# A change to a kernel

A Trainium2 kernel in raw Bass. Each change is traced through the code before it is run; then its result is given, and at the end why.

## The inputs

From the reference program:

~~~python
kernel_name = 'mk_cond_seq_d4_seqx_r4_70ffb0'
~~~

The reference program's inputs, by name, type and shape:

~~~text
x: float32 [8, 512, 256]
cond_1024: float32 [8, 256]
condB_cfgscale: float32 [8]
L0_cond_wi: float32 [256, 256]
L0_cond_ni: float32 [256]
L0_cond_wf: float32 [256, 256]
L0_cond_nf: float32 [256]
L0_cond_wg: float32 [256, 256]
L0_cond_ng: float32 [256]
L0_cond_wo: float32 [256, 256]
L0_cond_no_: float32 [256]
L0_cond_gn: float32 [256]
L0_cond_wm1: float32 [2048, 256]
L0_cond_nm1: float32 [256]
L0_cond_wm2: float32 [256, 1024]
L0_cond_nm2: float32 [1024]
L0_cond_wa0: float32 [256, 256]
L0_cond_na0: float32 [256]
L0_cond_wa1: float32 [1792, 256]
L0_cond_na1: float32 [256]
L0_cond_wa2: float32 [256, 896]
L0_cond_na2: float32 [896]
L0_cond_wa3: float32 [1536, 256]
L0_cond_ba3: float32 [1536]
L0_cond_na3: float32 [256]
L0_cond_wr: float32 [1536]
L0_cond_wa4: float32 [1536, 1536]
L0_cond_ba4: float32 [1536]
L0_cond_na4: float32 [1536]
L1_cond_norm_in_w: float32 [256]
L1_cond_pre_w: float32 [256, 256]
L1_cond_harm_w: float32 [256, 16]
L1_cond_harm_b: float32 [256]
L1_cond_style_w: float32 [256, 256]
L1_cond_merge_w: float32 [256, 512]
L1_cond_merge_b: float32 [256]
L1_cond_ffn_w1: float32 [1024, 256]
L1_cond_ffn_b1: float32 [1024]
L1_cond_ffn_w2: float32 [256, 1024]
L1_cond_ffn_b2: float32 [256]
L1_cond_norm_out_w: float32 [256]
L2_cond_norm1_g: float32 [256]
L2_cond_norm1_b: float32 [256]
L2_cond_Wq: float32 [256, 256]
L2_cond_Wk: float32 [256, 256]
L2_cond_Wv: float32 [256, 256]
L2_cond_Wo: float32 [256, 256]
L2_cond_norm2_g: float32 [256]
L2_cond_norm2_b: float32 [256]
L2_cond_W1: float32 [256, 1024]
L2_cond_W2: float32 [1024, 256]
L2_cond_ada_W: float32 [256, 1536]
L2_cond_ada_b: float32 [1536]
L3_cond_Wm: float32 [256, 1536]
L3_cond_bm: float32 [1536]
L3_cond_Lam_re: float32 [64]
L3_cond_Lam_im: float32 [64]
L3_cond_B_re: float32 [64, 256]
L3_cond_B_im: float32 [64, 256]
L3_cond_C_re: float32 [256, 64]
L3_cond_C_im: float32 [256, 64]
L3_cond_D_diag: float32 [256]
L3_cond_log_step: float32 [64]
L3_cond_Wc: float32 [256, 512]
L3_cond_bc: float32 [512]
L3_cond_W1: float32 [256, 1024]
L3_cond_b1: float32 [1024]
L3_cond_W2: float32 [1024, 256]
L3_cond_b2: float32 [256]
~~~

## The kernel

This version passes the check below. Parts that the changes do not touch are left out, as marked.

~~~python
from contextlib import ExitStack
import concourse.bass as bass
from concourse import mybir
P = 128
ALU = mybir.AluOpType
ACT = mybir.ActivationFunctionType
AX = mybir.AxisListType
F32 = mybir.dt.float32
BF16 = mybir.dt.bfloat16
B, L, D = 8, 512, 256
T = L // P
KD = D // P
FF = 4 * D
KF = FF // P
ADA_H = 64 * ((int(D * 4.0 * 2 / 3) + 255) // 64)
OUT6 = 6 * D
ROUND = 12582912.0
class Signal:
    def __init__(self, nc, name, per=T, step=1, primed=0):
        self.sem = nc.alloc_semaphore(name)
        self.per, self.step, self.primed = per, step, primed
    def at(self, b, n):
        return b * (self.per * self.step) + (n + self.primed) * self.step
class Chain:
    def __init__(self, eng, sem, b=0, per=0):
        self.eng, self.sem, self.b, self.per, self.n = eng, sem, b, per, 0
    def link(self, instruction):
        self.n += 1
        instruction.then_inc(self.sem, 1)
        self.eng.wait_ge(self.sem, self.b * self.per + self.n if self.per else self.n)
    def close(self):
        assert self.n == self.per, (self.n, self.per)
class Small:
    def __init__(self, tile):
        self.tile, self.used = tile, 0
    def __call__(self, *shape):
        n = 1
        for d in shape:
            n *= d
        part = self.tile[:, self.used:self.used + n]
        self.used += n
        assert self.used <= self.tile.shape[1], self.used
        if len(shape) == 2:
            part = part.rearrange("p (a b) -> p a b", a=shape[0])
        return part
def tok(t):
    return slice(t * P, (t + 1) * P)
def tile_of(b, t):
    return bass.ds(b * (T * D) + t * D, D)
def mm(nc, out, pairs, **kw):
    for i, (w, m) in enumerate(pairs):
        last = nc.tensor.matmul(out, w, m, start=(i == 0), stop=(i == len(pairs) - 1), **kw)
    return last
def turn(nc, out, in_, ident):
    return nc.tensor.matmul(out, in_, ident, is_transpose=True, start=True, stop=True)
def row_of(v):
    return v.rearrange("(a n) -> a n", a=1)
COND_W = [("wa0", KD, D), ("wa1", KD, 2 * ADA_H), ("wa2", ADA_H // P, D), ("wa3", KD, OUT6), ("wa4", OUT6 // P, OUT6)]
MAIN_W = [("wi", KD, D), ("wf", KD, D), ("wg", KD, D), ("wo", KD, D), ("wm1", KD, 2 * FF), ("wm2", KF, D)]
K6 = OUT6 // P
KA = ADA_H // P
PIECE = OUT6
LOAD4 = 2
COND_N = ("na0", "na1", "na2", "na3", "na4")
VECTORS = (("na0", KD), ("na1", KD), ("na2", KA), ("na3", KD), ("na4", K6), ("wr", K6), ("ba3", K6))
WM1 = len(COND_W) + 4
BY_DVE = (0, 1, 2, 3)
def pieces_of(i):
    _, k, n = (COND_W + MAIN_W)[i]
    return [(a, min(a + PIECE, k * n)) for a in range(0, k * n, PIECE)]
def piece_number(i, j):
    return sum(len(pieces_of(q)) for q in range(i)) + j
def sign_number(i, j):
    return sum(len(pieces_of(q)) for q in range(len(BY_DVE), i)) + j
def setup(nc, io, main, mean, ident, mod0, arena_a, arena_b, arena_c, x_res, x_loaded):
    groups = COND_W + MAIN_W
    with ExitStack() as ctx:
        def sb(name, shape, dt=F32):
            return ctx.enter_context(nc.sbuf_tensor("su_" + name, shape, dt))
        def ps(name, shape):
            return ctx.enter_context(nc.psum_tensor("su_" + name, shape, F32))
        def sem(name):
            return nc.alloc_semaphore("su_" + name)
        size = [k * n for _, k, n in groups]
        raw4, raw_main = sb("raw4", [P, size[4]]), arena_b
        first4, tern, at = arena_c[:, 0:PIECE].bitcast(BF16), [], size[2]
# ... lines 87 to 89 left out
        raw, at = {2: arena_a[:, 0:size[2]], 4: raw4[:]}, 0
# ... lines 91 to 93 left out
        at = 0
# ... lines 95 to 98 left out
        def codes(i, a, z):
            if i == 4:
                return first4[:, a:z] if a < 2 * PIECE else raw4[:, a - 2 * PIECE:a - PIECE].bitcast(BF16)[:, 0:PIECE]
            return (tern[i] if i < 4 else main[i - 5])[:, a:z]
# ... lines 103 to 116 left out
        def col(name):
            a = 0
            for other, k in VECTORS:
                if other == name:
                    return cols[:, a:a + k].rearrange("p (k a) -> p k a", a=1).to_broadcast([P, k, B])
                a += k
        def by_k(tile, k):
            return tile[:, 0:k * B].rearrange("p (k b) -> p k b", k=k)
        def over_k(tile, k):
            return tile[:, 0:k * B].rearrange("p (k b) -> p b k", k=k)
        def every(tile, k):
            return tile[:, 0:B].rearrange("p (a b) -> p a b", a=1).to_broadcast([P, k, B])
# ... lines 129 to 145 left out
        with nc.Block() as block:
            @block.sync
            def _(sp):
                def weight(i):
                    name, k, _ = groups[i]
                    sp.dma_start(raw[i].rearrange("p (k n) -> p k n", k=k), io["L0_cond_" + name].rearrange("(k p) n -> p k n", p=P)).then_inc(loaded[i], 16)
# ... lines 152 to 185 left out
                def absolute(i, first, end):
                    nonlocal done
                    if i != 4:
                        act.wait_ge(loaded[i], 16)
                    for j in range(first, end):
                        a, z = pieces_of(i)[j]
                        if i == 4 and j % LOAD4 == 0:
                            act.wait_ge(loaded4[j // LOAD4], 16)
                        if done:
                            act.wait_ge(abs_summed, done)
                        ac.activation(junk[:, 0:z - a], raw[i][:, a:z], ACT.Abs, accum_out=parts[:, i, j:j + 1]).then_inc(abs_summed, 1)
                        done += 1
                def sign(i):
                    for j, (a, z) in enumerate(pieces_of(i)):
                        act.wait_ge(rounded, piece_number(i, j) + 1)
                        if i == 4 and j >= 2:
                            act.wait_ge(signed, sign_number(i, j - 2) + 1)
                        ac.activation(codes(i, a, z), raw[i][:, a:z], ACT.Sign, bias=back[:]).then_inc(signed, 1)
# ... lines 204 to 222 left out
                def total(i, many=1):
                    if many == 1:
                        pe.wait_ge(asum_ready, i + 1 if i < 5 else i - 3)
                        source = asum[:, i:i + 1]
                    else:
                        pe.wait_ge(abs_summed, piece_number(5, 0) + many)
                        source = parts[:, i:i + many, 0]
                    if i:
                        pe.wait_ge(mean_ready, i if i <= 5 else i - 3)
                    nc.tensor.matmul(ps_total[:, i:i + many], ones[:], source, start=True, stop=True).then_inc(total_ready, 1)
                def squares(n):
                    pe.wait_ge(sqk_ready, n + 1)
                    nc.tensor.matmul(ps_sum[0:B, 0:1], sqk[:], ones[:, 0:1], start=True, stop=True).then_inc(summed, 1)
                def largest(i):
                    pe.wait_ge(pmax_ready, i + 1)
                    turn(nc, ps_max[0:B, 0:P], pmax[:], ident[:]).then_inc(max_turned, 1)
                def spread(n, many):
                    pe.wait_ge(diag_ready, n + 1)
                    nc.tensor.matmul(ps_all[:, 0:many * B], ones[0:B, :], diag[:, 0:many * B], start=True, stop=True).then_inc(all_ready, 1)
                def product(i):
                    k, n = groups[i][1], groups[i][2]
                    pe.wait_ge(q_ready, i + 1)
                    pe.wait_ge(clipped_ready, piece_number(i + 1, 0))
                    if i == 0:
                        pe.wait_ge(cols_ready, 1)
                    for c in range(n // P):
                        last = mm(nc, ps_t[:, c * B:(c + 1) * B], [(tern[i][:, m * n + c * P:m * n + (c + 1) * P], q[:, m * B:(m + 1) * B]) for m in range(k)])
                    last.then_inc(y_ready, 1)
# ... lines 251 to 294 left out
            def _(dve):
                V = nc.vector
# ... lines 297 to 309 left out
                def absolute(i, j):
                    a, z = pieces_of(i)[j]
                    if j == 0:
                        dve.wait_ge(loaded[i], 16)
                    V.tensor_reduce(parts[:, i, j:j + 1], raw[i][:, a:z], AX.X, ALU.add, apply_absolute_value=True).then_inc(abs_summed_v, 1)
                def whole(i, j):
                    a, z = pieces_of(i)[j]
                    V.tensor_scalar(raw[i][:, a:z], raw[i][:, a:z], inv[:, i:i + 1], ROUND, ALU.mult, ALU.add).then_inc(rounded, 1)
                def low(i, j):
                    a, z = pieces_of(i)[j]
                    dve.wait_ge(rounded, piece_number(i, j) + 1)
                    V.tensor_scalar(codes(i, a, z), raw[i][:, a:z], ROUND, 1.0, ALU.subtract, ALU.min).then_inc(lowered, 1)
                def clipped(i, j):
                    a, z = pieces_of(i)[j]
                    dve.wait_ge(lowered, piece_number(i, j) + 1)
                    V.tensor_scalar(codes(i, a, z), codes(i, a, z), -1.0, None, ALU.max).then_inc(clipped_ready, 1)
                def ternary(i, first, end):
                    for j in range(first, end):
                        whole(i, j)
                        if j > first:
                            clipped(i, j - 1)
                        low(i, j)
                    clipped(i, end - 1)
                def squared(k, n):
                    V.tensor_tensor(sq[:, 0:k * B], h[:, 0:k * B], h[:, 0:k * B], ALU.mult).then_inc(sq_ready, 1)
                    dve.wait_ge(sq_ready, n + 1)
                    V.tensor_reduce(sqk[:], over_k(sq, k), AX.X, ALU.add).then_inc(sqk_ready, 1)
                def mean_square(k, n, eps):
                    dve.wait_ge(summed, n + 1)
                    V.tensor_scalar(ms[:], ps_sum[0:B, 0:1], 1.0 / (k * P), eps, ALU.mult, ALU.add).then_inc(ms_ready, 1)
                def front(i, n):
                    k = width[i]
                    squared(k, n)
                    V.tensor_tensor(by_k(xn, k), by_k(h, k), col(COND_N[i]), ALU.mult).then_inc(xn_ready, 1)
                    mean_square(k, n, 1e-8)
                    dve.wait_ge(xn_ready, i + 1)
                    V.tensor_reduce(pmax[:], over_k(xn, k), AX.X, ALU.max, apply_absolute_value=True).then_inc(pmax_ready, 1)
                def peak(i):
                    dve.wait_ge(max_turned, i + 1)
                    V.tensor_reduce(top[:], ps_max[0:B, 0:P], AX.X, ALU.max).then_inc(top_ready, 1)
# ... lines 350 to 365 left out
                def quantised(i, n):
                    k = width[i]
                    step = Chain(dve, qv_step, i, 2)
                    dve.wait_ge(all_ready, n + 1)
                    step.link(V.tensor_tensor(by_k(qv, k), by_k(xn, k), every(ps_all, k), ALU.mult))
                    step.link(V.tensor_scalar(qv[:, 0:k * B], qv[:, 0:k * B], ROUND, None, ALU.add))
                    V.tensor_scalar(q[:, 0:k * B], qv[:, 0:k * B], ROUND, None, ALU.subtract).then_inc(q_ready, 1)
                    step.close()
                    if i < 4:
                        V.tensor_copy(out5[:], ps_all[:, B:2 * B]).then_inc(out5_ready, 1)
                def taken(i):
                    k = groups[i][2] // P
                    dve.wait_ge(out5_ready, i + 1)
                    dve.wait_ge(y_ready, i + 1)
                    V.tensor_tensor(by_k(h, k), by_k(ps_t, k), every(out5, k), ALU.mult).then_inc(h_ready, 1)
                    dve.wait_ge(h_ready, i + 1)
# ... lines 382 to 462 left out
POOL_TILES = (0, 2)
SP_TURN = (
    ("load_gate", 0, -108), ("load_norm", 0, -106), ("mods", 0, -108), ("load_style", 0, -110), ("load_mlp", 0, -108), ("mods", 1, -108))
POOL_TURN = (
# ... lines 467 to 471 left out
ACT_TURN = (
# ... lines 473 to 483 left out
PE_TURN = (
# ... lines 485 to 494 left out
DVE_TURN = (
# ... lines 496 to 506 left out
SP_BESIDE = ((("dup", 0, 0), ("dup", 1, 0)), (("nkeep", 0, 0), ("nkeep", 1, 0)))
POOL_BESIDE = {
# ... lines 509 to 512 left out
ACT_BESIDE = {
# ... lines 514 to 524 left out
PE_BESIDE = {
# ... lines 526 to 557 left out
DVE_BESIDE = {
# ... lines 559 to 571 left out
H_AT, XW_AT = 0, T * FF
ARENA_A = T * FF + T * 3 * D
S5_AT = 3 * KD * D + KD * D + KD * FF + KF * D + 2 * T * D // 16
GU_AT, XT_AT, HT_AT = 0, KF * L, KF * L + KD * L
Z_AT = HT_AT + KD * L
Z2_AT = Z_AT + KD * (L + 3)
G_AT = Z2_AT + KD * (L + 2)
ARENA_B = G_AT + KD * L
MX_AT, MX2_AT, TH_AT, SG_AT = 0, T * D, 2 * T * D, 3 * T * D
ARENA_C = 4 * T * D
NS = 64
TWO_PI = 6.283185307179586
TWO_PI_HI = 6.28125
DOUBLINGS = L.bit_length() - 1
W_IN_AT, W_OUT_AT, COS_AT, SIN_AT = 0, D, 2 * D, 2 * D + L
DECAY_AT = 2 * D + 2 * L
PREP3 = DECAY_AT + 2
B2_AT, B1_AT = DECAY_AT + 2, DECAY_AT + 2 + D
GATE_AT = KD * FF + KF * D
def view(arena, at, *shape):
    n = 1
    for d in shape:
        n *= d
    part = arena[:, at:at + n]
    if len(shape) == 2:
        return part.rearrange("p (a b) -> p a b", a=shape[0])
    if len(shape) == 3:
        return part.rearrange("p (a b c) -> p a b c", a=shape[0], b=shape[1])
    return part
def attention_weights(arena):
    at, out = 0, {}
    for name, k, n in (("qkv", KD, 3 * D), ("o", KD, D), ("1", KD, FF), ("2", KF, D), ("cos", T, D // 16), ("sin", T, D // 16)):
        out[name] = view(arena, at, k, n)
        at += k * n
    assert at <= ARENA_A
    return out
def steps(table):
    first, last = min(-a for _, _, a in table), B + max(-a for _, _, a in table)
    for b in range(first, last):
        for stage, n, ahead in table:
            if 0 <= b + ahead < B:
                yield stage, n, b + ahead
def layers01(nc, io, w, mean, ident, mod0, style1, mods, mod2, mod3, skip3, prep3, arena_a, arena_b, arena_c, x_res, x_loaded, psum, att):
    H2 = io["c_harmonics"].shape[0]
    with ExitStack() as ctx:
        def sb(name, shape, dt=F32):
            return ctx.enter_context(nc.sbuf_tensor("l0_" + name, shape, dt))
        def sem(name):
            return nc.alloc_semaphore("l0_" + name)
        def sig(name, per=T, step=1):
            return Signal(nc, "l0_" + name, per, step)
# ... lines 623 to 660 left out
        at = 2304 + 2 * KD * OUT6
# ... lines 662 to 703 left out
        base_ready, merged, merge_ready, ssq4_ready, rstd4_ready, yn_ready = (
            sig("base_ready"), sig("merged"), sig("merge_ready"), sig("ssq4_ready"), sig("rstd4_ready", 1), sig("yn_ready"))
        turned4, hT_ready, f1_ready, gu_ready, f2_ready, x3_ready = (
            sig("turned4", KD), sig("hT_ready", KD), sig("f1_ready", KF), sig("gu_ready", KF), sig("f2_ready"), sig("x3_ready"))
        dve_step, pool_step = sem("dve_step"), sem("pool_step")
        small_loaded, weights_loaded, harm_halved, harm_done, tanh_ready = (
# ... lines 710 to 719 left out
        def x_tile(e, t):
            return x_res[:, (e * T + t) * D:(e * T + t + 1) * D]
        def two_banks(a):
            return psum[:, a:a + 2, :].rearrange("p a b -> p (a b)")
        def o_bank(t):
            return (2, 1, 0, 2)[t]
        with nc.Block() as block:
# ... lines 727 to 819 left out
                def root(out, sums, scale, eps, source, signal):
                    step.link(gp.tensor_scalar(sums, source, scale, eps, ALU.mult, ALU.add))
                    gp.tensor_tensor(out, sums, half[:, 0:T], ALU.pow).then_inc(signal.sem, 1)
# ... lines 823 to 981 left out
            def _(act):
                ac = nc.scalar
                def squares(e, t, source, out, done, scratch):
                    if t:
                        act.wait_ge(done.sem, done.at(e, t))
                    ac.activation(scratch[:], source, ACT.Square, accum_out=out[:, t:t + 1]).then_inc(done.sem, 1)
                for stage, t, e in steps(ACT_TURN):
# ... lines 989 to 1107 left out
                    elif stage == "gelu":
                        act.wait_ge(f1_ready.sem, f1_ready.at(e, t + 1))
                        if e:
                            act.wait_ge(f2_ready.sem, f2_ready.at(e - 1, T))
                        ac.activation(gu[:, t, :], psum[:, 6 + t % 2, :], ACT.Gelu, bias=b_f1[:, t:t + 1]).then_inc(gu_ready.sem, 1)
                    att.act(act, ACT_BESIDE.get((stage, t, e), ()))
            @block.tensor
            def _(pe):
                for stage, t, e in steps(PE_TURN):
# ... lines 1117 to 1208 left out
                        if e:
                            continue
                        source, cond, width, at = (w_ada, cT, 6 * KD, 0) if t == 0 else (w_m, condT, 6 * KD, 6 * KD)
                        if t == 0:
                            pe.wait_ge(ada_loaded, 16 * 8)
                            pe.wait_ge(cT_ready, 1)
                            pe.wait_ge(tanh_ready, KD)
                        else:
                            pe.wait_ge(wm_loaded, 16 * 6)
                            pe.wait_ge(rows_ready, 1)
                        for j in range(width):
                            mm(nc, psum[:, 7, (at + j) * B:(at + j + 1) * B], [(source[:, k, tok(j)], cond[:, k, :]) for k in range(KD)])
                        for j in range(2 * KD if t else 0):
                            mm(nc, psum[:, 7, (at + width + j) * B:(at + width + j + 1) * B], [(w_c[:, k, tok(j)], cond[:, k, :]) for k in range(KD)])
                        for i in range(2):
                            last = mm(nc, psum[0:B, 6, i * D:(i + 1) * D], [(cond[:, k, :], source[:, k, (3 * i + 2) * D:(3 * i + 3) * D]) for k in range(KD)])
                        last.then_inc(mods_done, 1)
                    elif stage == "s5p":
                        if e < B - 1:
                            continue
                        pe.wait_ge(bb_ready, 2)
                        for k in range(KD):
                            last = turn(nc, psum[:, 2, tok(k)], bb[:, tok(k)], ident[:])
                        last.then_inc(bb_turned, 1)
                        turn(nc, psum[0:2 * KD * B, 2, tok(KD)], skip_cols.rearrange("p a b -> p (a b)"), ident[:]).then_inc(bb_turned, 1)
                    elif stage == "turn":
                        pe.wait_ge(xn_ready.sem, xn_ready.at(e, T))
                        if t:
                            pe.wait_ge(xT_ready.sem, xT_ready.at(e, t))
                        elif e:
                            pe.wait_ge(hT_ready.sem, hT_ready.at(e - 1, KD))
                        else:
                            pe.wait_ge(row_ready, 1)
                        for i in range(T):
                            last = turn(nc, psum[:, 3, tok(i)], xn[:, i, tok(t)], ident[:])
                        last.then_inc(turned3.sem, 1)
                    elif stage == "pre":
                        pe.wait_ge(xT_ready.sem, xT_ready.at(e, KD))
                        if t:
                            pe.wait_ge(zc_ready.sem, zc_ready.at(e, t))
                        elif e == 0:
                            pe.wait_ge(weights_scaled, 2)
                        mm(nc, psum[:, 3, :], [(w_pre[:, k, tok(t)], xT[:, k, :]) for k in range(KD)]).then_inc(z_ready.sem, 1)
                    elif stage == "dots":
                        pe.wait_ge(gsq_ready.sem, gsq_ready.at(e, KD))
                        for i in range(T):
                            mm(nc, psum[:, 3, i:i + 1], [(g[:, k, tok(i)], styleT[:, k, e:e + 1]) for k in range(KD)])
                        for i in range(T):
                            last = mm(nc, psum[:, 3, T + i:T + i + 1], [(gsq[:, k, tok(i)], one[:]) for k in range(KD)])
                        last.then_inc(dots_ready.sem, 1)
                    elif stage == "merge":
                        if t:
                            pe.wait_ge(merge_ready.sem, merge_ready.at(e, t))
                        else:
                            pe.wait_ge(dots_taken.sem, dots_taken.at(e, 1))
                        mm(nc, psum[:, 3, 0:D], [(xT[:, k, tok(t)], w_merge[:, k, :]) for k in range(KD)])
                        mm(nc, psum[:, 3, D:2 * D], [(g[:, k, tok(t)], w_merge[:, KD + k, :]) for k in range(KD)]).then_inc(merged.sem, 1)
                    elif stage == "turn2":
                        pe.wait_ge(yn_ready.sem, yn_ready.at(e, T))
                        if t:
                            pe.wait_ge(hT_ready.sem, hT_ready.at(e, t))
                        for i in range(T):
                            last = turn(nc, psum[:, 3, tok(i)], y[:, i, tok(t)], ident[:])
                        last.then_inc(turned4.sem, 1)
                    elif stage == "f1":
                        if t >= 2:
                            pe.wait_ge(gu_ready.sem, gu_ready.at(e, t - 1))
                        else:
                            pe.wait_ge(hT_ready.sem, hT_ready.at(e, KD))
                            if e:
                                pe.wait_ge(x3_ready.sem, x3_ready.at(e - 1, 3 + t))
                            else:
                                pe.wait_ge(weights_scaled, 2 * KD)
                                pe.wait_ge(rows_ready, 2)
                        mm(nc, psum[:, 6 + t % 2, :], [(w_f1[:, k, tok(t)], hT[:, k, :]) for k in range(KD)]).then_inc(f1_ready.sem, 1)
                    elif stage == "f2":
                        i = t // 2
                        if t == 0:
                            pe.wait_ge(gu_ready.sem, gu_ready.at(e, KF))
                        elif t % 2 == 0 and i >= 2:
                            pe.wait_ge(x3_ready.sem, x3_ready.at(e, i - 1))
                        for f in range(t % 2 * T, t % 2 * T + T):
                            last = pe.matmul(psum[:, 6 + i % 2, 0:D], gu[:, f, tok(i)], w_f2[:, f, :], start=(f == 0), stop=(f == KF - 1))
                        if t % 2:
                            last.then_inc(f2_ready.sem, 1)
                    if (stage, t, e) == ("pre", 1, B - 1):
                        pe.wait_ge(x2_ready.sem, x2_ready.at(e, T))
                        pe.wait_ge(front_loaded, 16 * 5)
                    att.pe(pe, PE_BESIDE.get((stage, t, e), ()))
            @block.vector
            def _(dve):
                V = nc.vector
                step = Chain(dve, dve_step)
                def scales(amax, root, deq, qs, weight_mean, done):
                    step.link(V.tensor_tensor(deq[:], amax[:], root[:], ALU.mult))
                    step.link(V.tensor_scalar(deq[:], deq[:], 1e-5, 1.0 / 127.0, ALU.max, ALU.mult))
                    step.link(V.reciprocal(qs[:], deq[:]))
                    V.tensor_scalar(deq[:], deq[:], weight_mean, None, ALU.mult)
                    V.tensor_tensor(qs[:], qs[:], root[:], ALU.mult).then_inc(done.sem, 1)
                dve.wait_ge(x_loaded, 16)
                step.link(V.tensor_scalar(mean["ifg"][:, :, 1], mean["ifg"][:, :, 1], 0.5, None, ALU.mult))
                for stage, t, e in steps(DVE_TURN):
                    if stage == "stats":
                        if e:
                            dve.wait_ge(rstd_ready.sem, rstd_ready.at(e - 1, 1))
                        if t == 0:
                            for i in range(T):
                                last = V.bn_stats(bn[:, i, :], x_tile(e, i))
                            last.then_inc(bn_ready.sem, 1)
                        else:
                            dve.wait_ge(bn_ready.sem, bn_ready.at(e, 1))
                            for i in range(T):
                                V.bn_aggr(mv[:, i, :], bn[:, i, :]).then_inc(stats.sem, 1)
                    elif stage == "xw":
                        if e == 0 and t == 0:
                            dve.wait_ge(ifg_loaded, 16 * 3)
                        dve.wait_ge(mx_ready.sem, mx_ready.at(e, t + 1))
                        if e:
                            dve.wait_ge(turned.sem, turned.at(e - 1, t + 1))
                        V.tensor_tensor(xw[:, t, :, :], mx[:, t:t + 1, :].to_broadcast([P, 3, D]), n_ifg[:], ALU.mult).then_inc(xw_ready.sem, 1)
                    elif stage == "amax":
                        dve.wait_ge(xw_ready.sem, xw_ready.at(e, t + 1))
                        if e:
                            dve.wait_ge(qs_ready.sem, qs_ready.at(e - 1, 1))
                        V.tensor_reduce(amax[:, t, :], xw[:, t, :, :], AX.X, ALU.max, apply_absolute_value=True).then_inc(amax_ready.sem, 1)
                    elif stage == "qs":
                        dve.wait_ge(amax_ready.sem, amax_ready.at(e, T))
                        dve.wait_ge(rms_ready.sem, rms_ready.at(e, 1))
                        roots = rms[:].rearrange("p (t a) -> p t a", a=1).to_broadcast([P, T, 3])
                        step.link(V.tensor_tensor(deq[:], amax[:], roots, ALU.mult))
                        step.link(V.tensor_scalar(deq[:], deq[:], 1e-5, 1.0 / 127.0, ALU.max, ALU.mult))
                        step.link(V.reciprocal(qs[e % 2][:], deq[:]))
                        V.tensor_tensor(deqw[e % 2][:], deq[:], mean["ifg"].to_broadcast([P, T, 3]), ALU.mult)
                        V.tensor_tensor(qs[e % 2][:], qs[e % 2][:], roots, ALU.mult).then_inc(qs_ready.sem, 1)
                    elif stage == "qT":
                        dve.wait_ge(turned.sem, turned.at(e, t + 1))
                        if e or t >= 2:
                            dve.wait_ge(y_ready.sem, y_ready.at(e, t - 1))
                        V.tensor_scalar(qT[:, t % 2, :, :].rearrange("p a n -> p (a n)"), two_banks(0)[:, 0:3 * D], ROUND, None,
                                        ALU.subtract).then_inc(qT_ready.sem, 1)
                    elif stage == "niv":
                        dve.wait_ge(th_ready.sem, th_ready.at(e, t + 1))
                        V.scalar_tensor_tensor(out=si[:, t, :], in0=th[:, t, :], scalar=1.0, in1=si[:, t, :],
                                               op0=ALU.subtract, op1=ALU.mult).then_inc(niv_ready.sem, 1)
                    elif stage == "scan":
                        dve.wait_ge(fi_ready.sem, fi_ready.at(e, T))
                        for k in range(KD):
                            last = V.tensor_tensor_scan(oT[:, k, :], fT[:, k, :], iT[:, k, :], 0.0, ALU.mult, ALU.add)
                        last.then_inc(scanned.sem, 1)
                    elif stage == "u":
                        dve.wait_ge(ssqo_ready.sem, ssqo_ready.at(e, t + 1))
                        dve.wait_ge(sgn_ready.sem, sgn_ready.at(e, t + 1))
                        V.tensor_tensor(u[:, t, :], psum[:, o_bank(t), 0:D], sg[:, t, :], ALU.mult).then_inc(u_ready.sem, 1)
                    elif stage == "amaxo":
                        dve.wait_ge(xo_ready.sem, xo_ready.at(e, T))
                        V.tensor_reduce(amaxo[:], xo[:], AX.X, ALU.max, apply_absolute_value=True).then_inc(amaxo_ready.sem, 1)
# ... lines 1365 to 1472 left out
                        def all_batches(a, k):
                            return a.rearrange("p (k a) -> p k a", a=1).to_broadcast([P, k, B])
# ... lines 1475 to 1561 left out
HEADS, HD = 16, D // 16
SROWS = 6 * HD
MROWS = 3
HGROUP = 4
NG = HEADS // HGROUP
UNITS = HEADS * T
BLOCK = 2 * HD
VSTEP = HD + 1
PRE = 3 * HD
Q_ROWS = ((0, 0, 48), (48, 16, 16), (64, 0, 32))
K_ROWS = ((0, 0, 32), (32, 16, 16), (48, 0, 48))
COPIES = 2 * (len(Q_ROWS) + len(K_ROWS))
TURN = (
# ... lines 1575 to 1600 left out
TAIL = (
# ... lines 1602 to 1606 left out
def attention_order(b):
    return [(stage, n, b + ahead) for stage, n, ahead in (TAIL if b == B else TURN) if 0 <= b + ahead < B]
class Attention:
    def __init__(self, rest, sync, pool, act, pe, dve, next_loads):
        self.rest, self.sync, self.pool, self.act, self.pe, self.dve, self.next_loads = rest, sync, pool, act, pe, dve, next_loads
FRONT_TILES = (
# ... lines 1613 to 1615 left out
FRONT_BYTES = 49888
def front_tiles(nc):
    with ExitStack() as ctx:
        return {name: ctx.enter_context(nc.sbuf_tensor("l2_" + name, list(shape), dt)) for name, shape, dt in FRONT_TILES}
def attention(nc, io, ident, nT, mods, mod2, mod3, prep3, arena_a, arena_b, arena_c, x_res, psum, front):
    def sem(name):
        return nc.alloc_semaphore("l2_" + name)
    def sig(name, per=T, step=1):
        return Signal(nc, "l2_" + name, per, step)
# ... lines 1625 to 1652 left out
    proj_ready = add1_ready = x1_ready = stats2 = rstd2_ready = xn2_ready = turned2 = hT_ready = None
    f1_ready = gu_ready = f2_ready = add2_ready = x_ready = None
    def rest(sb):
        nonlocal prob, gu, tokens, turned_over
        nonlocal gate_loaded, next_loaded, st_ready, exp_ready, pv_ready, ou_ready, ou_turned, on_ready, on_turned, onT_ready
        nonlocal proj_ready, add1_ready, x1_ready, stats2, rstd2_ready, xn2_ready, turned2, hT_ready
        nonlocal f1_ready, gu_ready, f2_ready, add2_ready, x_ready
        v.append(sb("v1", [P, T, VSTEP * HEADS + BLOCK - VSTEP]))
        prob = sb("prob", [P, 2, T, L])
# ... lines 1662 to 1669 left out
        stats2, rstd2_ready, xn2_ready, turned2, hT_ready = sig("stats2"), sig("rstd2_ready", 1), sig("xn2_ready"), sig("turned2", KD), sig("hT_ready", KD)
        f1_ready, gu_ready, f2_ready, add2_ready, x_ready = sig("f1_ready", KF), sig("gu_ready", KF), sig("f2_ready"), sig("add2_ready"), sig("x_ready")
    def bf(a):
        return psum[:, a, :].bitcast(BF16)
    def x_tile(e, t):
        return x_res[:, (e * T + t) * D:(e * T + t + 1) * D]
    def value_bank(g):
        return 5 if g == NG - 1 else 6
    def mlp_bank(e, t):
        return 5 + t % 2 if e == B - 1 else 5 if t < 2 else 1
    def turn_bank(e, n):
        return n + (6 if e else 4)
    def qk_bank(e):
        return 6 if e else 4
    def v_bank(e):
        return 7 if e else 5
    def max_bank(e, n):
        return 5 if e == 0 and n < 2 else 7
# ... lines 1688 to 1735 left out
    def act(act, items):
        for stage, n, e in items:
# ... lines 1738 to 1755 left out
            elif stage == "f1":
                act.wait_ge(f1_ready.sem, f1_ready.at(e, n + 1))
                act.activation(gu[:, n, :], psum[:, 5 + n % 2, :], ACT.Gelu).then_inc(gu_ready.sem, 1)
            elif stage == "turn":
                act.wait_ge(turned.sem, turned.at(e, n + 1))
# ... lines 1761 to 1768 left out
                values = v[e % 2][:, n, 0:HEADS * VSTEP].rearrange("p (h c) -> p h c", c=VSTEP)[:, :, 0:HD]
                act.activation(values, psum[:, v_bank(e), 0:D].rearrange("p (h d) -> p h d", h=HEADS), ACT.Copy).then_inc(v_ready.sem, 1)
            elif stage in ("qturn", "kturn"):
                i = 0 if stage == "qturn" else 1
                if n == 0 and e:
                    act.wait_ge(dup_loaded.sem, dup_loaded.at(e, 0))
                act.wait_ge(qk_turned.sem, qk_turned.at(e, 2 * n + i + 1))
                act.activation(early[0:2 * PRE, i, :, tok(n)], bf(0)[0:2 * PRE, :].rearrange("p (h n) -> p h n", h=8),
                               ACT.Copy).then_inc(early_ready.sem, 1)
    def pe(pe, items):
        for stage, n, e in items:
            if stage == "st":
                s, j = n // HGROUP, n % HGROUP
                if e < 2 and n == 0:
                    pe.wait_ge(ones_ready, e + 1)
                if s % T == 0 and j == 0:
                    pe.wait_ge(nm_loaded.sem, nm_loaded.at(e, MROWS * (s // T + 1)))
                if n >= 2 or e:
                    pe.wait_ge(exp_ready.sem, exp_ready.at(e, n - 1))
                head = s // T * HGROUP + j
                pe.matmul(psum[:, 2 + n % 2, :], kT[e % 2][:, head, tok(s % T)], qT[e % 2][:, head, :], start=True, stop=True).then_inc(st_ready.sem, 1)
            elif stage == "pv":
                g, kt = n // T, n % T
                pe.wait_ge(exp_ready.sem, exp_ready.at(e, HGROUP * (n + 1)))
                if kt == 0 and (g or e):
                    pe.wait_ge(ou_ready.sem, ou_ready.at(e, g))
                for j in range(HGROUP):
                    at = (g * HGROUP + j) * VSTEP
                    last = pe.matmul(psum[j * BLOCK:(j + 1) * BLOCK, 4, :], v[e % 2][:, kt, at:at + BLOCK], prob[:, n % 2, j, :],
                                     start=(kt == 0), stop=(kt == T - 1), tile_position=(0, j * BLOCK))
                last.then_inc(pv_ready.sem, 1)
            elif stage == "outurn":
                pe.wait_ge(ou_ready.sem, ou_ready.at(e, n + 1))
                if n == 0 and e:
                    pe.wait_ge(gu_ready.sem, gu_ready.at(e - 1, KF))
                elif n == 0:
                    pe.wait_ge(r_ready.sem, r_ready.at(e + 1, T))
                elif n == NG - 1 and e:
                    pe.wait_ge(add2_ready.sem, add2_ready.at(e - 1, 2))
                elif n == 1:
                    pe.wait_ge(on_ready.sem, on_ready.at(e, 1))
                elif n == 2:
                    pe.wait_ge(onT_ready.sem, onT_ready.at(e, 1))
                for t in range(T):
                    last = turn(nc, psum[:, value_bank(n), tok(t)], ou[:, tok(t)], ident[:])
                last.then_inc(ou_turned.sem, 1)
            elif stage == "onturn":
                pe.wait_ge(on_ready.sem, on_ready.at(e, 2 * (n + 1)))
                for t in range(T):
                    last = turn(nc, psum[:, 6 - n, tok(t)], tokens[:, t, tok(n)], ident[:])
                last.then_inc(on_turned.sem, 1)
            elif stage == "proj":
                if n == 0:
                    pe.wait_ge(onT_ready.sem, onT_ready.at(e, KD))
                elif n == 2:
                    pe.wait_ge(add1_ready.sem, add1_ready.at(e, 1))
                mm(nc, psum[:, 5, n % 2 * D:(n % 2 + 1) * D], [(turned_over[:, k, tok(n)], w_o[:, k, :]) for k in range(KD)]).then_inc(proj_ready.sem, 1)
            elif stage == "turn2":
                if n == 0:
                    pe.wait_ge(xn2_ready.sem, xn2_ready.at(e, T))
                else:
                    pe.wait_ge(hT_ready.sem, hT_ready.at(e, n))
                for t in range(T):
                    last = turn(nc, psum[:, 5, tok(t)], tokens[:, t, tok(n)], ident[:])
                last.then_inc(turned2.sem, 1)
            elif stage == "f1":
                if n == 0:
                    pe.wait_ge(hT_ready.sem, hT_ready.at(e, KD))
                elif n == 1:
                    if e + 2 < B:
                        pe.wait_ge(r_ready.sem, r_ready.at(e + 2, T))
                    pe.wait_ge(on_ready.sem, on_ready.at(e, NG))
                else:
                    pe.wait_ge(gu_ready.sem, gu_ready.at(e, n - 1))
                mm(nc, psum[:, 5 + n % 2, :], [(w_1[:, k, tok(n)], turned_over[:, k, :]) for k in range(KD)]).then_inc(f1_ready.sem, 1)
            elif stage == "f2":
                t, q = n // 4, n % 4
                if n == 0:
                    pe.wait_ge(gu_ready.sem, gu_ready.at(e, KF))
                elif q == 0 and e == B - 1:
                    pe.wait_ge(add2_ready.sem, add2_ready.at(e, t - 1))
                elif q == 0 and t == 2:
                    pe.wait_ge(max_ready.sem, max_ready.at(min(e + 2, B - 1), 48 if e + 2 < B else UNITS))
                elif q == 0:
                    pe.wait_ge(add2_ready.sem, add2_ready.at(e, t))
                for f in (2 * q, 2 * q + 1):
                    last = pe.matmul(psum[:, mlp_bank(e, t), 0:D], gu[:, f, tok(t)], w_2[:, f, :], start=(f == 0), stop=(f == KF - 1))
                if q == 3:
                    last.then_inc(f2_ready.sem, 1)
            elif stage == "turn":
                if n == 0:
                    pe.wait_ge(xn_ready.sem, xn_ready.at(e, T))
                    if e >= 2:
                        pe.wait_ge(on_ready.sem, on_ready.at(e - 2, NG - 1))
                elif e:
                    pe.wait_ge(nT_ready.sem, nT_ready.at(e - 1, NG - 2))
                for t in range(T):
                    last = turn(nc, psum[:, turn_bank(e, n), tok(t)], xn[:, t, tok(n)], ident[:])
                last.then_inc(turned.sem, 1)
            elif stage == "qkv":
                if n == 0:
                    pe.wait_ge(xT_ready.sem, xT_ready.at(e, KD))
                    if e:
                        pe.wait_ge(nT_ready.sem, nT_ready.at(e - 1, NG - 1))
                else:
                    pe.wait_ge(r_ready.sem, r_ready.at(e, n))
                    pe.wait_ge(v_ready.sem, v_ready.at(e, n))
                mm(nc, psum[:, qk_bank(e), :], [(xT[:, k, tok(n)], w_qkv[:, k, 0:2 * D]) for k in range(KD)])
                mm(nc, psum[:, v_bank(e), 0:D], [(xT[:, k, tok(n)], w_qkv[:, k, 2 * D:3 * D]) for k in range(KD)]).then_inc(qkv_ready.sem, 1)
            elif stage in ("qturn", "kturn"):
                i = 0 if stage == "qturn" else 1
                if i:
                    pe.wait_ge(early_ready.sem, early_ready.at(e, 2 * n + 1))
                else:
                    pe.wait_ge(parts_ready.sem, parts_ready.at(e, n + 1))
                    if n:
                        pe.wait_ge(early_ready.sem, early_ready.at(e, 2 * n))
                    elif e:
                        pe.wait_ge(max_ready.sem, max_ready.at(e - 1, 48))
                    else:
                        pe.wait_ge(identb_ready, 1)
                for h in range(HEADS // 2):
                    last = turn(nc, bf(0)[0:2 * PRE, tok(h)], part[:, i, 2 * h:2 * h + 2, :, :].rearrange("p h a d -> p (h a d)"), identb[:])
                last.then_inc(qk_turned.sem, 1)
            elif stage == "s":
                if n == 0:
                    pe.wait_ge(dup_loaded.sem, dup_loaded.at(e, 2 * COPIES))
                    if e:
                        pe.wait_ge(max_ready.sem, max_ready.at(e - 1, UNITS))
                elif n == 48:
                    pe.wait_ge(early_ready.sem, early_ready.at(min(e + 1, B - 1), 2 * T))
                    if e >= 2:
                        pe.wait_ge(add2_ready.sem, add2_ready.at(e - 2, T))
                if n >= 2:
                    pe.wait_ge(max_ready.sem, max_ready.at(e, n - 1))
                pe.matmul(psum[:, n % 2, :], qT[e % 2][0:SROWS, n // T, tok(n % T)], kT[e % 2][0:SROWS, n // T, :],
                          start=True, stop=True).then_inc(s_ready.sem, 1)
            elif stage == "nturn":
                pe.wait_ge(npart_ready.sem, npart_ready.at(e, n + 1))
                if n or e:
                    pe.wait_ge(nT_ready.sem, nT_ready.at(e, n))
                front = e + 1 if n == NG - 1 else e
                pe.wait_ge(v_ready.sem, v_ready.at(min(front, B - 1), T))
                if n == 2 and e + 1 < B:
                    pe.wait_ge(xT_ready.sem, xT_ready.at(e + 1, KD))
                for t in range(T):
                    last = turn(nc, bf(max_bank(e, n))[0:MROWS * HGROUP, 512 + t * P:512 + (t + 1) * P], npart[:, t, :, :].rearrange("p a h -> p (a h)"), identb[:])
                last.then_inc(n_turned.sem, 1)
    def dve(dve, items):
        def norm(e, bn, moments, counted, before=None):
            for t in range(T):
                if before is not None:
                    dve.wait_ge(before.sem, before.at(e, t + 1))
                last = dve.bn_stats(bn[:, t, :], x_tile(e, t))
            dve_chain.link(last)
            for t in range(T):
                dve.bn_aggr(moments[:, t, :], bn[:, t, :]).then_inc(counted.sem, 1)
        def normed(e, dst, moments, root, ready, done):
            dve.wait_ge(ready.sem, ready.at(e, 1))
            for t in range(T):
                dve.tensor_scalar(dst[:, t, :], x_tile(e, t), moments[:, t, 0:1], root[:, t:t + 1], ALU.subtract, ALU.mult).then_inc(done.sem, 1)
# ... lines 1930 to 2019 left out
def layer2(nc, att):
    def turns():
        for b in range(B + 1):
            yield from attention_order(b)
    with ExitStack() as ctx:
        def sb(name, shape, dt=F32):
            return ctx.enter_context(nc.sbuf_tensor("l2_" + name, shape, dt))
# ... lines 2027 to 2030 left out
            def _(sp):
                att.sync(sp, turns())
                att.next_loads(sp)
            @block.gpsimd
            def _(pool):
                att.pool(pool, (("ones", 0, 1), *turns()))
            @block.scalar
            def _(act):
                att.act(act, turns())
            @block.tensor
            def _(pe):
                att.pe(pe, turns())
            @block.vector
            def _(dve):
                att.dve(dve, turns())
# ... lines 2046 to 2056 left out
def layer3(nc, ident, mods, skip3, arena_b, arena_c, x_res, out, psum):
    with ExitStack() as ctx:
        def sb(name, shape, dt=F32):
            return ctx.enter_context(nc.sbuf_tensor("l3_" + name, shape, dt))
        def sem(name):
            return nc.alloc_semaphore("l3_" + name)
        def sig(name, per=T, step=1):
            return Signal(nc, "l3_" + name, per, step)
# ... lines 2065 to 2082 left out
        stats2, rstd2_ready, xn2_ready, turned2, hT_ready = sig("stats2"), sig("rstd2_ready", 1), sig("xn2_ready"), sig("turned2", KD), sig("hT_ready", KD)
        f1_ready, gu_ready, f2_ready, add2_ready, y_ready, stored = (
            sig("f1_ready", KF), sig("gu_ready", KF), sig("f2_ready"), sig("add2_ready"), sig("y_ready"), sig("stored", 1, 16))
        dve_step, pool_step = sem("dve_step"), sem("pool_step")
        def x_tile(e, t):
            return x_res[:, (e * T + t) * D:(e * T + t + 1) * D]
        def x_batch(e):
            return x_res[:, e * T * D:(e + 1) * T * D].rearrange("p (t d) -> p t d", t=T)
        def skip_row(e, i):
            return skip[:, e, i:i + 1, :].to_broadcast([P, T, D])
        def s5_bank(pair):
            return 7 - pair
        with nc.Block() as block:
            @block.sync
            def _(sp):
                rows = skip3.rearrange("(a i k b) n -> a b i k n", a=1, i=2, k=KD)
                for first, end, loaded in ((0, 1, skip_loaded[0]), (1, B, skip_loaded[1])):
                    for e in range(first, end):
                        for i in range(2):
                            sp.dma_start(skip[:, e, i, :].rearrange("p (k n) -> p k n", k=KD), rows[:, e, i, :, :].to_broadcast([P, KD, P])).then_inc(loaded, 16)
                for b in range(0, B):
                    sp.wait_ge(y_ready.sem, y_ready.at(b, T))
                    sp.dma_start(out[b:b + 1, :, :].rearrange("b (t p) d -> p (b t) d", p=P),
                                 x_res[:].rearrange("p (n d) -> p n d", d=D)[:, b * T:(b + 1) * T, :]).then_inc(stored.sem, 16)
                sp.wait_ge(stored.sem, stored.at(B, 0))
# ... lines 2108 to 2134 left out
            def _(act):
                for stage, n, e in steps(ACT_TURN3):
# ... lines 2137 to 2150 left out
                    elif stage == "f1":
                        act.wait_ge(f1_ready.sem, f1_ready.at(e, n + 1))
                        if e:
                            act.wait_ge(f2_ready.sem, f2_ready.at(e - 1, T))
                        act.activation(gu[:, n, :], psum[:, n % 2, :], ACT.Gelu_apprx_tanh, bias=b_1[:, n:n + 1]).then_inc(gu_ready.sem, 1)
            @block.tensor
            def _(pe):
                for stage, n, e in steps(PE_TURN3):
# ... lines 2159 to 2187 left out
                    elif stage == "f1":
                        if n == 0:
                            pe.wait_ge(hT_ready.sem, hT_ready.at(e, KD))
                        if n >= 2:
                            pe.wait_ge(gu_ready.sem, gu_ready.at(e, n - 1))
                        mm(nc, psum[:, n % 2, :], [(w_1[:, k, tok(n)], hT[:, k, :]) for k in range(KD)]).then_inc(f1_ready.sem, 1)
                    elif stage == "f2":
# ... lines 2195 to 2198 left out
                        for f in range(KF):
                            if n == 0:
                                pe.wait_ge(gu_ready.sem, gu_ready.at(e, f + 1))
                            last = pe.matmul(psum[:, 2 + n % 2, 0:D], gu[:, f, tok(n)], w_2[:, f, :], start=(f == 0), stop=(f == KF - 1))
                        last.then_inc(f2_ready.sem, 1)
# ... lines 2204 to 2254 left out
def build(nc, io, out):
    with ExitStack() as ctx:
        def sb(name, shape, dt=F32):
            return ctx.enter_context(nc.sbuf_tensor("k_" + name, shape, dt))
# ... lines 2259 to 2263 left out
        mod2 = nc.dram_tensor("mod2", (B, 2 * D), F32, kind="Internal").ap()
        mod3 = nc.dram_tensor("mod3", (B, 2 * D), F32, kind="Internal").ap()
        prep3 = nc.dram_tensor("prep3", (P, PREP3), F32, kind="Internal").ap()
        skip3 = nc.dram_tensor("skip3", (2 * KD * B, P), F32, kind="Internal").ap()
        front = front_tiles(nc)
        start = nc.snapshot_sems()
        with ExitStack() as l0:
            def sb0(name, shape, dt=F32):
                return l0.enter_context(nc.sbuf_tensor("k_" + name, shape, dt))
# ... lines 2273 to 2275 left out
            x_loaded = nc.alloc_semaphore("x_loaded")
            before = nc.snapshot_sems()
            mod0 = nc.dram_tensor("mod0", (B, OUT6), F32, kind="Internal").ap()
# ... lines 2279 to 2286 left out
            style1 = nc.dram_tensor("style1", (B, D), F32, kind="Internal").ap()
            psum = ctx.enter_context(nc.psum_tensor("k_psum", [P, 8, 512], F32))
# ... lines 2289 to 2295 left out
def reset_semaphores(nc, start):
    nc.clear_and_free_semaphores(nc.allocated_since(start))
    nc.all_engine_barrier()
TURNED = ("L0_cond_wi", "L0_cond_wf", "L0_cond_wg", "L0_cond_wo", "L0_cond_wm1", "L0_cond_wm2", "L0_cond_wa0", "L0_cond_wa1", "L0_cond_wa2",
          "L0_cond_wa3", "L0_cond_wa4", "L1_cond_pre_w", "L1_cond_harm_w", "L1_cond_style_w", "L1_cond_merge_w", "L1_cond_ffn_w1",
          "L1_cond_ffn_w2", "L3_cond_C_re", "L3_cond_C_im")
COLUMNS = ("L1_cond_harm_b", "L1_cond_norm_in_w", "L1_cond_norm_out_w", "L1_cond_ffn_b1", "L2_cond_norm1_g", "L2_cond_norm1_b",
           "L2_cond_norm2_g", "L2_cond_norm2_b", "L2_cond_ada_b", "L3_cond_bm", "L3_cond_bc", "L3_cond_b1", "L3_cond_D_diag")
def shape_constants():
    import numpy as np
    pos = (np.arange(L) / max(1, L - 1)).astype(np.float32)
    ang = (2.0 * np.pi * pos[:, None].astype(np.float64) * np.arange(1, 9)[None, :])
    harmonics = np.stack([np.sin(ang), np.cos(ang)], axis=-1).reshape(L, 16).T
    inv_freq = (1.0 / 10000.0 ** (np.arange(0, 16, 2, dtype=np.float32) / 16)).astype(np.float32)
    freqs = (np.arange(L, dtype=np.float32)[:, None] * inv_freq[None, :]).astype(np.float64)
    cos = np.concatenate([np.cos(freqs), np.cos(freqs)], -1)
    sin = np.concatenate([-np.sin(freqs), np.sin(freqs)], -1)
    spread = np.zeros((P, P), np.float32)
    spread[(np.arange(P) // BLOCK) * BLOCK + HD, np.arange(P)] = 1.0
    return {"c_spread": spread, "c_harmonics": np.ascontiguousarray(harmonics, np.float32), "c_cos": cos.astype(np.float32), "c_sin": sin.astype(np.float32)}
def arrays_of(inputs):
    import numpy as np
    arrays = {}
    for name, a in inputs.items():
        a = np.asarray(a)
        arrays[name] = np.ascontiguousarray(a.T if name in TURNED else a)
        if name in COLUMNS:
            arrays[name + "_col"] = np.ascontiguousarray(a.reshape(-1, P).T)
    arrays["condT"] = np.ascontiguousarray(np.asarray(inputs["cond_1024"]).T)
    arrays.update(shape_constants())
    return arrays
def kernel(**inputs):
    import numpy as np
    from concourse import bacc
    from concourse.bass_utils import run_bass_kernel_spmd
    nc = bacc.Bacc("TRN2", target_bir_lowering=False, num_devices=1)
    arrays = arrays_of(inputs)
    io = {name: nc.dram_tensor("in_" + name, a.shape, mybir.dt.from_np(a.dtype), kind="ExternalInput").ap() for name, a in arrays.items()}
    out = nc.dram_tensor("out", (B, L, D), F32, kind="ExternalOutput").ap()
    build(nc, io, out)
    r = run_bass_kernel_spmd(nc, [{"in_" + name: a for name, a in arrays.items()}], core_ids=[0])
    return r.results[0]["out"]
~~~

## The check

Each version is built for the chip and then run in the instruction-level simulator with its race detector on. The run must end, and the outputs must be finite and agree with the reference within bounds. A version can fail by a data race, a semaphore race, a deadlock, NaN or inf, wrong values, a read of memory that it has not written, or a refusal by the build. The simulator fills memory that was never written with NaN and refuses most reads of bytes that still belong to an earlier tile.

## Change 1, to the kernel above

~~~diff
--- before.py
+++ after.py
@@ -1283,8 +1283,8 @@
                         mm(nc, psum[:, 6 + t % 2, :], [(w_f1[:, k, tok(t)], hT[:, k, :]) for k in range(KD)]).then_inc(f1_ready.sem, 1)
                     elif stage == "f2":
                         i = t // 2
-                        if t == 0:
-                            pe.wait_ge(gu_ready.sem, gu_ready.at(e, KF))
+                        if t < 2:
+                            pe.wait_ge(gu_ready.sem, gu_ready.at(e, KF - 1 + t))
                         elif t % 2 == 0 and i >= 2:
                             pe.wait_ge(x3_ready.sem, x3_ready.at(e, i - 1))
                         for f in range(t % 2 * T, t % 2 * T + T):
@@ -1843,8 +1843,8 @@
                 mm(nc, psum[:, 5 + n % 2, :], [(w_1[:, k, tok(n)], turned_over[:, k, :]) for k in range(KD)]).then_inc(f1_ready.sem, 1)
             elif stage == "f2":
                 t, q = n // 4, n % 4
-                if n == 0:
-                    pe.wait_ge(gu_ready.sem, gu_ready.at(e, KF))
+                if n in (0, 3):
+                    pe.wait_ge(gu_ready.sem, gu_ready.at(e, KF - 1 + n // 3))
                 elif q == 0 and e == B - 1:
                     pe.wait_ge(add2_ready.sem, add2_ready.at(e, t - 1))
                 elif q == 0 and t == 2:
~~~

### Trace

1. The diff, hunk by hunk.
   - Hunk 1, `layers01` PE stage `f2`: the single wait of t=0 on `gu_ready.at(e, KF)` becomes two, `at(e, 7)` at t=0 and `at(e, 8)` at t=1 (KF = 1024/128 = 8). It touches `gu`, PSUM banks 6 and 7, and semaphore `gu_ready`.
   - Hunk 2, attention PE stage `f2`: the wait at n=0 becomes `at(e, 7)`, and n=3 gains `at(e, 8)`. It touches that `gu`, banks 5, 6 and 1, and its own `gu_ready`.

2. Hunk 1, values. `sig("gu_ready", KF)` has step 1 and per 8, so `at(e, m)` = 8e+m. For e=0, t=0 waits 7 and t=1 waits 8; for e=3, 31 and 32; for e=7, 63 and 64. The only printed incrementer is `ac.activation(gu[:, t, :], ...).then_inc(gu_ready.sem, 1)` on ACT, which the Trainium skill (tensor engine page) gives as strict FIFO. Value 8e+7 therefore means gelus 0 to 6 of batch e. Stage f1 already waits on intermediate counts of this semaphore, such as `gu_ready.at(e, t - 1)`, so an intermediate count is not a new kind of wait.

3. Hunk 1, does t=0 read an unfinished `gu`? `range(t % 2 * T, t % 2 * T + T)` gives f=0..3 at t=0 and f=4..7 at t=1. Slices 0..3 are done at count 7. Slice 7 is first read at t=1, behind count 8. Later stages t=2..7 follow t=1 if the table runs t upward; PE_TURN is left out, but the accumulation `start=(f == 0)`, `stop=(f == KF - 1)` needs that order within each pair.

4. Hunk 1, does t=0 write a bank still being read? It writes `psum[:, 6 + i % 2, 0:D]` with i=0, bank 6. Gelu reads `psum[:, 6 + t % 2, :]`: gelu 6 reads bank 6, gelu 7 reads bank 7. At count 7, gelu 6 is finished, and the one possibly running is in bank 7. The PSUM page of the Trainium skill says different banks run clean. Bank 7 is next written by f2 at t=2 (i=1), after the count-8 wait on the same queue. Earlier x3 reads of bank 6 are covered by f1's `x3_ready.at(e - 1, 3 + t)`, unchanged.

5. Hunk 1, the branch chain. Previously t=1 matched nothing, since `t % 2 == 0` was false; moving it into the first branch loses no x3 wait. t=4 and t=6 keep `x3_ready.at(e, 1)` and `at(e, 2)`. Could something issued between t=0 and t=1 have leaned on count 8? PE_BESIDE and PE_TURN are left out; no printed line puts a bank-7 write in that gap.

6. Hunk 2, values and reads. `KF - 1 + n // 3` is 7 for n=0 and 8 for n=3. The loop reads f=2q, 2q+1: n=0 reads 0,1; n=1 reads 2,3; n=2 reads 4,5; n=3 reads 6,7. Seven gelus cover slices 0..6, and slice 7 is first touched at n=3, behind count 8. n=4 (t=1, f=0,1) follows on the same queue.

7. Hunk 2, banks. For t=0, `mlp_bank` gives 5, both for e=7 (5 + 0) and for smaller e. ACT reads `psum[:, 5 + n % 2, :]`: gelu 6 bank 5, gelu 7 bank 6. Count 7 frees bank 5 and leaves gelu 7 in bank 6. At e=7, t=1 uses bank 6, starting at n=4, after the count-8 wait at n=3.

8. Hunk 2, other bank-6 writers in the gap n=0..3. `outurn` at n=0 carries its own `gu_ready.at(e - 1, KF)` and precedes `onturn` of that batch through `on_ready`. `turn` and `qkv` of e+2 come before f1 n=1, which waits `r_ready.at(e + 2, T)`. A collision there is closed by those lines, though TURN itself is left out.

9. Hunk 2, branch chain and hang. n=3 has q=3 and formerly matched no branch, so no `add2_ready` or `max_ready` wait is displaced. Gelu 7 depends on f1 n=7, issued before f2, so the later wait cannot close a cycle. `f2_ready` is incremented at q=3, behind count 8, so consumers keep their ordering; reuse of `gu` waits on the same f2 completions as before.

10. Weighing: no read of an unfinished slice, no shared bank, no lost wait. The riskiest new access is f2's first write to bank 6 (hunk 1) or bank 5 (hunk 2) while the last gelu runs; `psum[:, 6 + t % 2, :]` and `psum[:, 5 + n % 2, :]` place that gelu in the other bank. The forecast is a pass, with unseen turn tables as the residual risk.

Verdict before the run: it passes the check (chance of passing: 93 in 100).

### Result

The version passed the check. It also gave the right result on a Trainium2 chip.

## Why change 1 passed

A near version failed with a data race:

~~~text
PsumBankConflict: PSUM bank conflict (core 0): PE WRITE(k_psum) and the earlier Activation READ(k_psum) both use PSUM bank 6, partitions 0-31, and nothing orders them: the earlier instruction is Activation instruction #968 and engine PE is only synchronized with Activation instructions through #967.
Prior Instruction I-4572 : ACT Activation wait:S[l0_f2_ready]>=28 out=[dt.float32@k_arena_b_set+3072:[[9226, 128], [1, 512]]] in=[dt.float32@k_psum_set+3072:[[4096, 128], [1, 512]], dt.float32@l0_small_set+287:[[400, 128], [1, 1]], 1, 0] func=ActivationFunctionType.Gelu  update:S[l0_gu_ready]++1
[cut]
~~~

From that version to this one:

~~~diff
--- before.py
+++ after.py
@@ -1285,5 +1285,5 @@
                         i = t // 2
                         if t < 2:
-                            pe.wait_ge(gu_ready.sem, gu_ready.at(e, T * (t + 1)))
+                            pe.wait_ge(gu_ready.sem, gu_ready.at(e, KF - 1 + t))
                         elif t % 2 == 0 and i >= 2:
                             pe.wait_ge(x3_ready.sem, x3_ready.at(e, i - 1))
@@ -1844,6 +1844,6 @@
             elif stage == "f2":
                 t, q = n // 4, n % 4
-                if n < 4:
-                    pe.wait_ge(gu_ready.sem, gu_ready.at(e, 2 * (n + 1)))
+                if n in (0, 3):
+                    pe.wait_ge(gu_ready.sem, gu_ready.at(e, KF - 1 + n // 3))
                 elif q == 0 and e == B - 1:
                     pe.wait_ge(add2_ready.sem, add2_ready.at(e, t - 1))
~~~

The change starts `f2` before the last Gelu of a batch has finished. It could break in two ways: a read of an unfinished `gu` slice, or a PE write into a bank that a Gelu still reads.

In `layers01`, `f2` at t=0 writes `psum[:, 6 + i % 2, 0:D]` with i=0, bank 6. Gelu t reads `psum[:, 6 + t % 2, :]`, so Gelus 4 and 6 read bank 6 and Gelu 7 reads bank 7. `gu_ready.at(e, KF - 1 + t)` gives 7 at t=0: Gelu 6 is done, and only Gelu 7, in bank 7, can still run. Slices 4 to 7 are read at t=1, behind count 8.

The near version waited `T * (t + 1)`, which is 4 at t=0. That covers the slices 0 to 3 it reads, but not bank 6. Its message names a PE write against a Gelu read of bank 6, ordered only through Activation #967 where #968 was needed. The rule, from the message and the PSUM page, is that two engines on one bank and quadrant must be ordered, whatever the addresses.

The attention hunk has the same shape in bank 5: count 7 frees it and Gelu 7 reads bank 6. The near version's count there was 2; no run shows that site failing.

The trace in hindsight. Steps 4 and 7 decided it: count 7 finishes the Gelu that shares the first `f2` bank and leaves Gelu 7 in the other one. Steps 3 and 6 cover the data reads. Step 3 leaned on the left-out PE_TURN, step 5 on that table and PE_BESIDE, and step 8 on the left-out TURN; the pass settles those doubts for the simulator, and the separate chip run gave the right result.

To carry over. When a wait before an accumulating matmul is loosened to a smaller count, check that count against both the slices the matmul reads and the last reader of the PSUM bank it writes; the bank may need the larger count.
